# Operand roles of queries and keys in the first attention's score matmuls

A Trainium2 kernel in raw Bass, reviewed for correctness before it was run.

## The reference

~~~python
import numpy as np
import jax
import jax.numpy as jnp
def _softmax(x, axis=-1):
    return jax.nn.softmax(x, axis=axis)
def _gelu(x):
    return jax.nn.gelu(x, approximate=True)
def _silu(x):
    return jax.nn.silu(x)
def _sigmoid(x):
    return jax.nn.sigmoid(x)
def _layernorm(x, axis=-1, eps=1e-05):
    m = jnp.mean(x, axis=axis, keepdims=True)
    v = jnp.var(x, axis=axis, keepdims=True)
    return (x - m) / jnp.sqrt(v + eps)
def _scatter_add(tgt, idx, src, axis=0):
    return tgt.at[idx].add(src)
def _segment_sum(src, seg, n):
    return jax.ops.segment_sum(src, seg, n)
kernel_name = 'mk_vit_tower_d1_tok_img768_r4_277655'
def setup_inputs(seed: int=0):
    np.random.seed(seed)
    _w = jnp.asarray
    def _rec_inputs():
        import jax
        import jax.numpy as jnp
        _rk = jax.random.key(seed)
        x = -0.000356955 + 1 * jax.random.normal(jax.random.fold_in(_rk, 1), (64, 3, 96, 96), jnp.float32)
        return x
    x = _rec_inputs()
    def _L0_tok_setup():
        import jax, jax.numpy as jnp
        import numpy as np
        IMAGE_SIZE = 224
        PATCH = 16
        HIDDEN = 192
        C = 3
        key = jax.random.key(seed)
        k1, k2, k3 = jax.random.split(key, 3)
        img = jax.random.normal(k1, (128, C, IMAGE_SIZE, IMAGE_SIZE), dtype=jnp.float32)
        d_in = C * PATCH * PATCH
        bound = 1.0 / np.sqrt(d_in)
        W = jax.random.uniform(k2, (HIDDEN, d_in), jnp.float32, -bound, bound)
        b = jax.random.uniform(k3, (HIDDEN,), jnp.float32, -bound, bound)
        return {'img': img, 'W': W, 'b': b}
    _L0_tok_all = _L0_tok_setup()
    _L0_tok_in = {k: v for k, v in _L0_tok_all.items() if k in ('W', 'b')}
    del _L0_tok_all
    def _L0_attn_setup():
        import jax, jax.numpy as jnp
        import numpy as np
        D_MODEL = 192
        N_HEAD = 12
        D_HEAD = D_MODEL // N_HEAD
        N_CTX = 512
        ROPE_BASE = float(N_CTX)
        SCALE = 1
        EPS = 1e-06
        def _rope_tables(seq_len):
            inv_freq = 1.0 / ROPE_BASE ** (jnp.arange(0, D_HEAD, 2, dtype=jnp.float32) / D_HEAD)
            t = jnp.arange(seq_len, dtype=jnp.float32)
            freqs = jnp.outer(t, inv_freq)
            return (jnp.cos(freqs), jnp.sin(freqs))
        def _rmsnorm(x, g):
            return x * jax.lax.rsqrt(jnp.mean(x * x, axis=-1, keepdims=True) + EPS) * g
        def _apply_rope(x, cos, sin):
            d = D_HEAD // 2
            x1, x2 = (x[..., :d], x[..., d:])
            c = cos[None, :, None, :]
            s = sin[None, :, None, :]
            return jnp.concatenate([x1 * c + x2 * s, -x1 * s + x2 * c], axis=-1)
        key = jax.random.key(seed)
        ks = jax.random.split(key, 10)
        sd = 1.0 / np.sqrt(D_MODEL)
        x = jax.random.normal(ks[0], (2, N_CTX, D_MODEL), jnp.float32)
        Wq = jax.random.uniform(ks[1], (D_MODEL, D_MODEL), jnp.float32, -sd, sd)
        bq = jax.random.uniform(ks[2], (D_MODEL,), jnp.float32, -sd, sd)
        Wk = jax.random.uniform(ks[3], (D_MODEL, D_MODEL), jnp.float32, -sd, sd)
        bk = jax.random.uniform(ks[4], (D_MODEL,), jnp.float32, -sd, sd)
        Wv = jax.random.uniform(ks[5], (D_MODEL, D_MODEL), jnp.float32, -sd, sd)
        bv = jax.random.uniform(ks[6], (D_MODEL,), jnp.float32, -sd, sd)
        Wo = jax.random.uniform(ks[7], (D_MODEL, D_MODEL), jnp.float32, -sd, sd)
        g = 1.0 + 0.1 * jax.random.normal(ks[8], (D_HEAD,), jnp.float32)
        return {'x': x, 'Wq': Wq, 'bq': bq, 'Wk': Wk, 'bk': bk, 'Wv': Wv, 'bv': bv, 'Wo': Wo, 'g': g}
    _L0_attn_all = _L0_attn_setup()
    _L0_attn_in = {k: v for k, v in _L0_attn_all.items() if k in ('Wq', 'bq', 'Wk', 'bk', 'Wv', 'bv', 'Wo', 'g')}
    del _L0_attn_all
    def _L0_ffn_setup():
        import jax, jax.numpy as jnp
        import numpy as np
        DIM = 192
        NUM_HEADS = 12
        HEAD_DIM = DIM // NUM_HEADS
        SCALE = HEAD_DIM ** (-0.5)
        NUM_EXPERTS = 8
        RANK = 16
        ALPHA = 32
        TOPK = 2
        SCALING = ALPHA / RANK
        B, S = (8, 256)
        key = jax.random.key(seed)
        ks = jax.random.split(key, 12)
        d, e, r = (DIM, NUM_EXPERTS, RANK)
        inp = {'x': jax.random.normal(ks[0], (B, S, d), jnp.float32), 'Wg': jax.random.normal(ks[1], (e, d), jnp.float32) * 0.02, 'bg': jax.random.normal(ks[2], (e,), jnp.float32) * 0.02, 'Wqkv': jax.random.normal(ks[3], (3 * d, d), jnp.float32) * 0.02, 'bqkv': jax.random.normal(ks[4], (3 * d,), jnp.float32) * 0.02, 'Wproj': jax.random.normal(ks[5], (d, d), jnp.float32) * 0.02, 'bproj': jax.random.normal(ks[6], (d,), jnp.float32) * 0.02, 'A': jax.random.normal(ks[7], (e, r, d), jnp.float32) * 0.05, 'ba': jax.random.normal(ks[8], (e, r), jnp.float32) * 0.02, 'Bm': jax.random.normal(ks[9], (e, 3 * d, r), jnp.float32) * 0.05, 'bb': jax.random.normal(ks[10], (e, 3 * d), jnp.float32) * 0.02}
        return inp
    _L0_ffn_all = _L0_ffn_setup()
    _L0_ffn_in = {k: v for k, v in _L0_ffn_all.items() if k in ('Wg', 'bg', 'Wqkv', 'bqkv', 'Wproj', 'bproj', 'A', 'ba', 'Bm', 'bb')}
    del _L0_ffn_all
    return {'x': x, 'L0_tok_W': _L0_tok_in['W'], 'L0_tok_b': _L0_tok_in['b'], 'L0_attn_Wq': _L0_attn_in['Wq'], 'L0_attn_bq': _L0_attn_in['bq'], 'L0_attn_Wk': _L0_attn_in['Wk'], 'L0_attn_bk': _L0_attn_in['bk'], 'L0_attn_Wv': _L0_attn_in['Wv'], 'L0_attn_bv': _L0_attn_in['bv'], 'L0_attn_Wo': _L0_attn_in['Wo'], 'L0_attn_g': _L0_attn_in['g'], 'L0_ffn_Wg': _L0_ffn_in['Wg'], 'L0_ffn_bg': _L0_ffn_in['bg'], 'L0_ffn_Wqkv': _L0_ffn_in['Wqkv'], 'L0_ffn_bqkv': _L0_ffn_in['bqkv'], 'L0_ffn_Wproj': _L0_ffn_in['Wproj'], 'L0_ffn_bproj': _L0_ffn_in['bproj'], 'L0_ffn_A': _L0_ffn_in['A'], 'L0_ffn_ba': _L0_ffn_in['ba'], 'L0_ffn_Bm': _L0_ffn_in['Bm'], 'L0_ffn_bb': _L0_ffn_in['bb']}
def reference(x, L0_tok_W, L0_tok_b, L0_attn_Wq, L0_attn_bq, L0_attn_Wk, L0_attn_bk, L0_attn_Wv, L0_attn_bv, L0_attn_Wo, L0_attn_g, L0_ffn_Wg, L0_ffn_bg, L0_ffn_Wqkv, L0_ffn_bqkv, L0_ffn_Wproj, L0_ffn_bproj, L0_ffn_A, L0_ffn_ba, L0_ffn_Bm, L0_ffn_bb):
    import jax
    import jax.numpy as jnp
    def _L0_tok_ref(img, W, b):
        import jax, jax.numpy as jnp
        import numpy as np
        IMAGE_SIZE = 224
        PATCH = 16
        HIDDEN = 192
        C = 3
        B, Cc, H, Wd = img.shape
        hp, wp = (H // PATCH, W // PATCH if False else Wd // PATCH)
        hp = H // PATCH
        x = img.reshape(B, Cc, hp, PATCH, wp, PATCH)
        x = x.transpose(0, 2, 4, 1, 3, 5)
        x = x.reshape(B, hp * wp, Cc * PATCH * PATCH)
        return jnp.einsum('bld,hd->blh', x, W) + b
    def _L0_attn_ref(x, Wq, bq, Wk, bk, Wv, bv, Wo, g):
        import jax, jax.numpy as jnp
        import numpy as np
        D_MODEL = 192
        N_HEAD = 12
        D_HEAD = D_MODEL // N_HEAD
        N_CTX = 512
        ROPE_BASE = float(N_CTX)
        SCALE = 1
        EPS = 1e-06
        def _rope_tables(seq_len):
            inv_freq = 1.0 / ROPE_BASE ** (jnp.arange(0, D_HEAD, 2, dtype=jnp.float32) / D_HEAD)
            t = jnp.arange(seq_len, dtype=jnp.float32)
            freqs = jnp.outer(t, inv_freq)
            return (jnp.cos(freqs), jnp.sin(freqs))
        def _rmsnorm(x, g):
            return x * jax.lax.rsqrt(jnp.mean(x * x, axis=-1, keepdims=True) + EPS) * g
        def _apply_rope(x, cos, sin):
            d = D_HEAD // 2
            x1, x2 = (x[..., :d], x[..., d:])
            c = cos[None, :, None, :]
            s = sin[None, :, None, :]
            return jnp.concatenate([x1 * c + x2 * s, -x1 * s + x2 * c], axis=-1)
        B, S, _ = x.shape
        q = (x @ Wq.T + bq).reshape(B, S, N_HEAD, D_HEAD)
        k = (x @ Wk.T + bk).reshape(B, S, N_HEAD, D_HEAD)
        v = (x @ Wv.T + bv).reshape(B, S, N_HEAD, D_HEAD)
        cos, sin = _rope_tables(S)
        q = _apply_rope(_rmsnorm(q, g), cos, sin)
        k = _apply_rope(_rmsnorm(k, g), cos, sin)
        scores = jnp.einsum('bqhd,bkhd->bhqk', q, k)
        causal = jnp.tril(jnp.ones((S, S), dtype=x.dtype))
        pattern = jnp.square(scores / D_HEAD) * causal
        z = jnp.einsum('bhqk,bkhd->bqhd', pattern, v).reshape(B, S, D_MODEL)
        return z @ Wo.T * SCALE
    def _L0_ffn_ref(x, Wg, bg, Wqkv, bqkv, Wproj, bproj, A, ba, Bm, bb):
        import jax, jax.numpy as jnp
        import numpy as np
        DIM = 192
        NUM_HEADS = 12
        HEAD_DIM = DIM // NUM_HEADS
        SCALE = HEAD_DIM ** (-0.5)
        NUM_EXPERTS = 8
        RANK = 16
        ALPHA = 32
        TOPK = 2
        SCALING = ALPHA / RANK
        B, S = (8, 256)
        b, s, d = x.shape
        t = b * s
        xf = x.reshape(t, d)
        probs = jax.nn.softmax(xf @ Wg.T + bg, axis=-1)
        top_w, top_idx = jax.lax.top_k(probs, TOPK)
        combine = jnp.zeros((t, NUM_EXPERTS), x.dtype).at[jnp.arange(t)[:, None], top_idx].add(top_w)
        h = jnp.einsum('td,erd->ter', xf, A) + ba
        hw = h * combine[:, :, None]
        delta = jnp.einsum('ter,eor->to', hw, Bm) + combine @ bb
        delta = delta * SCALING
        qkv = xf @ Wqkv.T + bqkv + delta
        qkv = qkv.reshape(b, s, 3, NUM_HEADS, HEAD_DIM)
        qkv = jnp.transpose(qkv, (2, 0, 3, 1, 4))
        q, k, v = (qkv[0], qkv[1], qkv[2])
        attn = jax.nn.softmax(jnp.einsum('bhsd,bhtd->bhst', q, k) * SCALE, axis=-1)
        out = jnp.einsum('bhst,bhtd->bhsd', attn, v)
        out = jnp.transpose(out, (0, 2, 1, 3)).reshape(b, s, d)
        return out @ Wproj.T + bproj
    h = _L0_tok_ref(x, L0_tok_W, L0_tok_b)
    h = h + _L0_attn_ref(_layernorm(h, axis=-1), L0_attn_Wq, L0_attn_bq, L0_attn_Wk, L0_attn_bk, L0_attn_Wv, L0_attn_bv, L0_attn_Wo, L0_attn_g)
    h = h + _L0_ffn_ref(_layernorm(h, axis=-1), L0_ffn_Wg, L0_ffn_bg, L0_ffn_Wqkv, L0_ffn_bqkv, L0_ffn_Wproj, L0_ffn_bproj, L0_ffn_A, L0_ffn_ba, L0_ffn_Bm, L0_ffn_bb)
    return h
_drawn_inputs = setup_inputs
def setup_inputs(seed=0):
    import zlib
    import numpy as np
    out = dict(_drawn_inputs(seed))
    spreads = {}
    factors = {'L0_attn_bq': 2.869,
     'L0_attn_bk': 2.908,
     'L0_ffn_Wg': 8.0,
     'L0_ffn_bg': 8.0,
     'L0_ffn_bqkv': 6.944,
     'L0_ffn_A': 8.0,
     'L0_ffn_ba': 8.0,
     'L0_ffn_Bm': 8.0,
     'L0_ffn_bb': 8.0,
     'L0_ffn_bproj': 8.0}
    for name, (base, spread) in spreads.items():
        noise = np.random.default_rng([zlib.crc32(name.encode()), seed]).standard_normal(out[name].shape)
        drawn = base * np.exp(spread * noise) if base else spread * noise
        out[name] = jnp.asarray(drawn.astype(out[name].dtype))
    for name, factor in factors.items():
        out[name] = (out[name] * factor).astype(out[name].dtype)
    return out
~~~

## The kernel before

This version gave wrong values:

~~~text
output 0 (64, 36, 192): relative error 9.802e-01 (under 2e-2 is asked for); farthest at (44, 31, 158): 17.368160247802734 for -16.69814682006836
~~~

Parts that the change does not touch are left out, as marked.

~~~python
import concourse.bass as bass
from concourse import mybir
from contextlib import ExitStack
def vit_tower(nc, x_tiles, w_tok, b_tok, w_qkv1, w_o1, g_rows, rope_rows, causal_keep,
              w_gate, w_qkv2, w_lora, w_proj, b_proj, image_rows, identity, out):
    fp32 = mybir.dt.float32
    fp32r = mybir.dt.float32r
    ALU = mybir.AluOpType
    ACT = mybir.ActivationFunctionType
    AX = mybir.AxisListType
    TILES, P, CK, T = x_tiles.shape
    D = w_tok.shape[2]
    H = 12
    DH = D // H
    HALF = DH // 2
    D2 = D - P
    SLOT = 64
    PAIR = P // SLOT
    GROUPS = H // PAIR
    GR = 2
    HR = GR * PAIR
    ROUNDS = H // HR
    VSLOT = 32
    VSTRIPS = P // VSLOT
    VGROUPS = H // VSTRIPS
    E = 8
    R = w_lora.shape[0]
    RANK = R // E
    SPLIT = 3 * DH
    KX = SPLIT + 3
    LN_EPS = 1e-5
    RMS_EPS = 1e-6
    LORA_SCALE = 2.0
    SM_SCALE = DH ** -0.5
    STAGES = 5
    with ExitStack() as ctx:
        def sb(name, shape, dtype=fp32):
            return ctx.enter_context(nc.sbuf_tensor(name, shape, dtype))
        def bank(name):
            return ctx.enter_context(nc.psum_tensor(name, [P, 512], fp32))
        def sem(name):
            return ctx.enter_context(nc.semaphore(name))
        tok_w = sb("tok_w", [P, CK, D])
        tok_b = sb("tok_b", [T, D])
        qkv1_w0 = sb("qkv1_w0", [P, 3 * D])
        qkv1_w1 = sb("qkv1_w1", [D2 + 1, 3 * D])
        o1_w = sb("o1_w", [P, VGROUPS, D])
        gate_w0 = sb("gate_w0", [P, R + E])
        gate_w1 = sb("gate_w1", [D2 + 1, R + E])
        qkv2_w0 = sb("qkv2_w0", [P, 3 * D])
        qkv2_w1 = sb("qkv2_w1", [D2 + 1 + E, 3 * D])
        lora_w = sb("lora_w", [R, 3 * D])
        proj_w0 = sb("proj_w0", [P, D])
        proj_w1 = sb("proj_w1", [D2, D])
        proj_b = sb("proj_b", [T, D])
        ident = sb("ident", [P, P])
        keep = sb("keep", [T, T])
        g_sb = sb("g_sb", [T, 2 * DH])
        rope_sb = sb("rope_sb", [T, 2 * DH])
        rope = sb("rope", [T, 2 * DH])
        minus_half = sb("minus_half", [T, 2 * H])
        x_sb = [sb(f"x_sb{i}", [P, CK, T]) for i in range(2)]
        out_sb = [sb(f"out_sb{i}", [T, D]) for i in range(2)]
        h0 = [sb(f"h0_{i}", [T, D]) for i in range(2)]
        qk1 = [sb(f"qk1_{i}", [T, 2 * H, DH]) for i in range(2)]
        v1 = [sb(f"v1_{i}", [T, H, VSLOT]) for i in range(2)]
        h1 = [sb(f"h1_{i}", [T, D]) for i in range(2)]
        h1b = [sb(f"h1b_{i}", [T, D]) for i in range(2)]
        v2 = [sb(f"v2_{i}", [T, H, VSLOT]) for i in range(2)]
        stat0 = sb("stat0", [T, 6])
        mv0 = sb("mv0", [T, 2])
        var0 = sb("var0", [T, 1])
        rstd0 = sb("rstd0", [T, 1])
        xn = sb("xn", [T, 2 * P])
        xnT = sb("xnT", [P, 2, T])
        sq = sb("sq", [T, 2 * H, DH])
        ss = sb("ss", [T, 2 * H])
        ms = sb("ms", [T, 2 * H])
        rms = sb("rms", [T, 2 * H])
        qkn = sb("qkn", [T, 2 * H, DH])
        own = sb("own", [T, 2 * H, DH])
        other = sb("other", [T, 2 * H, DH])
        qkr = sb("qkr", [T, 2 * H, DH])
        slot1 = sb("slot1", [T, 2 * H, SLOT], fp32r)
        q1T = sb("q1T", [P, GROUPS, T], fp32r)
        k1T = sb("k1T", [P, GROUPS, PAIR, T], fp32r)
        pat = sb("pat", [T, H, T])
        z1T = sb("z1T", [P, VGROUPS, T])
        stat1 = sb("stat1", [T, 6])
        mv1 = sb("mv1", [T, 2])
        var1 = sb("var1", [T, 1])
        rstd1 = sb("rstd1", [T, 1])
        xc = sb("xc", [T, 2 * P])
        x2T = sb("x2T", [P, 2, T])
        nmax = sb("nmax", [T, 1])
        ex = sb("ex", [T, 2 * E])
        exsum = sb("exsum", [T, 1])
        rsum = sb("rsum", [T, 1])
        lora_scale = sb("lora_scale", [T, 1])
        top = sb("top", [T, E])
        top2 = sb("top2", [T, E])
        rest = sb("rest", [T, 2 * E])
        picked = sb("picked", [T, E])
        hw = sb("hw", [T, E, RANK])
        catT = sb("catT", [P, 2, T])
        slot2 = sb("slot2", [T, 2 * H, SLOT], fp32r)
        q2T = sb("q2T", [P, GROUPS, T], fp32r)
        k2T = sb("k2T", [P, GROUPS, PAIR, T], fp32r)
        smax = sb("smax", [T, H])
        prob = sb("prob", [T, H, T])
        probT = sb("probT", [T, H, T])
        zsT = sb("zsT", [P, VGROUPS, T])
        rden = sb("rden", [T, H])
        z2 = sb("z2", [T, H, DH])
        z2T = sb("z2T", [P, 2, T])
        banks = [bank(f"bank{i}") for i in range(8)]
        ps_zs = banks[0][0:T, 0:H * VSLOT]
        ps_z2T = banks[0][:, 0:2 * T]
        ps_y2 = banks[0][0:T, 0:D]
        ps_tok = banks[0][0:T, 0:D]
        ps_xnT = banks[0][:, D:D + 2 * T]
        ps_qk1 = banks[2][0:T, 0:2 * D]
        ps_gate = banks[2][0:T, 0:R + E]
        ps_qk2 = banks[2][0:T, 0:2 * D]
        ps_v1 = banks[1][0:T, 0:D]
        ps_x2T = banks[1][:, D:D + 2 * T]
        ps_v2 = banks[7][0:T, 0:D]
        ps_slot1T = [banks[b][:, 0:2 * GR * T] for b in (3, 4, 3)]
        ps_s1 = [banks[b][0:T, 0:HR * T] for b in (4, 3, 4)]
        ps_z1T = banks[3][:, 0:VGROUPS * T]
        ps_y1 = banks[4][0:T, 0:D]
        ps_slot2T = [banks[b][:, 0:2 * GR * T] for b in (5, 6, 5)]
        ps_s2 = [banks[b][0:T, 0:HR * T] for b in (6, 5, 6)]
        ps_pT = [banks[b][0:T, 0:HR * T] for b in (7, 5, 6)]
# ... lines 135 to 139 left out
        slots_in = sem("slots_in")
        zeros_set = sem("zeros_set")
        fills_set = sem("fills_set")
        rope_set = sem("rope_set")
# ... lines 144 to 220 left out
        WEIGHTS = 9
        CONSTS = 3
# ... lines 223 to 237 left out
        FIRST = 6
        STEPS = TILES + STAGES - 1
# ... lines 240 to 279 left out
        def _(pe):
# ... lines 281 to 306 left out
            def project_qk1(s):
                if not s.began(0, 1):
                    pe.wait_ge(qkv1_in, 16 * 2)
                pe.wait_ge(xnT_copied, s.upto(0))
                if s.began(2, 1):
                    pe.wait_ge(slot2_set, s.upto(2, 1))
                if s.began(2):
                    pe.wait_ge(hw_set, s.upto(2))
                c = slice(0, 2 * D)
                nc.tensor.matmul(ps_qk1, xnT[:, 0, :], qkv1_w0[:, c], start=True, stop=False)
                nc.tensor.matmul(ps_qk1, xnT[0:D2 + 1, 1, :], qkv1_w1[:, c],
                                 start=False, stop=True).then_inc(qk1_done, 1)
            def project_v1(s):
                if not s.began(0, 1):
                    pe.wait_ge(qkv1_in, 16 * 2)
                pe.wait_ge(xnT_copied, s.upto(0))
                if s.began(2):
                    pe.wait_ge(x2T_copied, s.upto(2))
                c = slice(2 * D, 3 * D)
                nc.tensor.matmul(ps_v1, xnT[:, 0, :], qkv1_w0[:, c], start=True, stop=False)
                nc.tensor.matmul(ps_v1, xnT[0:D2 + 1, 1, :], qkv1_w1[:, c],
                                 start=False, stop=True).then_inc(v1_done, 1)
            def turn_slot1(s, i):
                pe.wait_ge(slot1_set, s.upto(1))
                if i == 0 and s.began(1, 1):
                    pe.wait_ge(z1T_copied, s.upto(1, 1))
                if i == 1 and s.began(1, 1):
                    pe.wait_ge(h1_set, s.upto(1, 1))
                if i == 2:
                    pe.wait_ge(slot1T_copied[0], s.upto(1))
                for part in range(2):
                    for g in range(GR):
                        p = part * H + PAIR * (i * GR + g)
                        src = slot1[:, p:p + PAIR, :].bitcast(fp32).rearrange("t h d -> t (h d)")
                        c = (part * GR + g) * T
                        mm = transpose(ps_slot1T[i][:, c:c + T], src)
                mm.then_inc(slot1T_done[i], 1)
            def scores1(s, i):
                pe.wait_ge(slot1T_copied[i], s.upto(1))
                if i == 0:
                    pe.wait_ge(slot1T_copied[1], s.upto(1))
                elif i == 1:
                    pe.wait_ge(slot1T_copied[2], s.upto(1))
                else:
                    pe.wait_ge(square_set[0], s.upto(1))
                for g in range(GR):
                    mm = nc.tensor.matmul(ps_s1[i][:, g * PAIR * T:(g + 1) * PAIR * T],
                                          q1T[:, i * GR + g, :],
                                          k1T[:, i * GR + g, :, :].rearrange("p h t -> p (h t)"),
                                          start=True, stop=True)
                mm.then_inc(s1_done[i], 1)
            def values1(s):
                pe.wait_ge(square_set[1], s.upto(1))
                for i in range(ROUNDS):
                    pe.wait_ge(pat_set[i], s.upto(1))
                    for h in range(i * HR, (i + 1) * HR):
                        g, j = h // VSTRIPS, h % VSTRIPS
                        mm = nc.tensor.matmul(ps_z1T[j * VSLOT:(j + 1) * VSLOT, g * T:(g + 1) * T],
                                              v1[s.par(1)][:, h, :], pat[:, h, :],
                                              start=True, stop=True)
                mm.then_inc(z1T_done, 1)
            def output1(s):
                if not s.began(1, 1):
                    pe.wait_ge(weights_in, 16 * WEIGHTS)
                pe.wait_ge(z1T_copied, s.upto(1))
                pe.wait_ge(square_set[2], s.upto(1))
                for g in range(VGROUPS):
                    mm = nc.tensor.matmul(ps_y1, z1T[:, g, :], o1_w[:, g, :],
                                          start=(g == 0), stop=(g == VGROUPS - 1))
                mm.then_inc(y1_done, 1)
            def turn_x2(s):
                pe.wait_ge(xc_set, s.upto(2))
                if s.began(2, 1):
                    pe.wait_ge(catT_copied, s.upto(2, 1))
                pe.wait_ge(v1_copied, s.upto(1))
                for c in range(2):
                    mm = transpose(ps_x2T[:, c * T:(c + 1) * T], xc[:, c * P:(c + 1) * P])
                mm.then_inc(x2T_done, 1)
            def gate(s):
                if not s.began(2, 1):
                    pe.wait_ge(weights_in, 16 * WEIGHTS)
                pe.wait_ge(x2T_copied, s.upto(2))
                if s.began(2, 1):
                    pe.wait_ge(slot2_set, s.upto(2, 1))
                pe.wait_ge(qk1_copied, s.upto(1))
                nc.tensor.matmul(ps_gate, x2T[:, 0, :], gate_w0[:, :], start=True, stop=False)
                nc.tensor.matmul(ps_gate, x2T[0:D2 + 1, 1, :], gate_w1[:, :],
                                 start=False, stop=True).then_inc(gate_done, 1)
            def turn_cat(s):
                pe.wait_ge(combine_set, s.upto(2))
                pe.wait_ge(hw_set, s.upto(2))
                pe.wait_ge(v1_copied, s.upto(0))
                transpose(ps_x2T[:, 0:T], xc[:, P:2 * P])
                transpose(ps_x2T[:, T:2 * T], hw[:, :, :].rearrange("t e r -> t (e r)"))\
                    .then_inc(catT_done, 1)
            def project_qk2(s):
# ... lines 403 to 420 left out
            def turn_slot2(s, i):
# ... lines 422 to 428 left out
                for part in range(2):
                    for g in range(GR):
                        p = part * H + PAIR * (i * GR + g)
                        src = slot2[:, p:p + PAIR, :].bitcast(fp32).rearrange("t h d -> t (h d)")
                        c = (part * GR + g) * T
                        mm = transpose(ps_slot2T[i][:, c:c + T], src)
                mm.then_inc(slot2T_done[i], 1)
            def scores2(s, i):
# ... lines 437 to 441 left out
                else:
                    pe.wait_ge(shift_set[0], s.upto(3))
                for g in range(GR):
                    mm = nc.tensor.matmul(ps_s2[i][:, g * PAIR * T:(g + 1) * PAIR * T],
                                          q2T[:, i * GR + g, :],
                                          k2T[:, i * GR + g, :, :].rearrange("p h t -> p (h t)"),
                                          start=True, stop=True)
                mm.then_inc(s2_done[i], 1)
# ... lines 450 to 496 left out
                if s0: turn_xn(s)
                if s1: scores1(s, 1)
                if s3: scores2(s, 2)
                if s1: scores1(s, 2)
                if s3: turn_prob(s, 0)
                if s0: project_qk1(s); project_v1(s)
                if s3: turn_prob(s, 1)
                if s2: turn_cat(s); project_qk2(s); project_v2(s)
                if s1: values1(s)
                if s3: turn_prob(s, 2)
                if s1: output1(s)
                if s3: values2(s)
            run(pe, step)
        @block.scalar
        def _(act):
            copy = nc.scalar.copy
            def copy_xnT(s):
                act.wait_ge(xnT_done, s.upto(0))
                copy(xnT[:, :, :], ps_xnT.rearrange("p (c t) -> p c t", c=2)).then_inc(xnT_copied, 1)
            def copy_qk1(s):
                act.wait_ge(qk1_done, s.upto(0))
                if s.began(0, 2):
                    act.wait_ge(qkn_set, s.upto(0, 2))
                copy(qk1[s.par(0)][:, :, :].rearrange("t h d -> t (h d)"), ps_qk1).then_inc(qk1_copied, 1)
            def copy_v1(s):
                act.wait_ge(v1_done, s.upto(0))
                if s.began(0, 2):
                    act.wait_ge(z1T_done, s.upto(0, 2))
                copy(v1[s.par(0)][:, :, 0:DH], ps_v1.rearrange("t (h d) -> t h d", d=DH)).then_inc(v1_copied, 1)
            def high_parts(slot, src, out_sem):
                q, k = slot[:, 0:H, :], slot[:, H:2 * H, :]
                for dst, part in ((q[:, :, 0:DH], 0), (q[:, :, 2 * DH:3 * DH], 0),
                                  (k[:, :, 0:DH], 1), (k[:, :, DH:2 * DH], 1)):
                    op = copy(dst, src[:, part * H:(part + 1) * H, :])
                op.then_inc(out_sem, 1)
            def high1(s):
                act.wait_ge(qkr_set, s.upto(0))
                if s.began(0, 1):
                    act.wait_ge(slot1T_done[1], s.upto(0, 1))
                    act.wait_ge(slot1T_done[2], s.upto(0, 1))
                high_parts(slot1, qkr[:, :, :], high1_set)
            def copy_slot1T(s, i):
                act.wait_ge(slot1T_done[i], s.upto(1))
                if s.began(1, 1):
                    act.wait_ge(s1_done[i], s.upto(1, 1))
                parts = ps_slot1T[i].rearrange("p (c g t) -> p c g t", c=2, g=GR)
                groups = slice(i * GR, (i + 1) * GR)
                copy(q1T[:, groups, :], parts[:, 0])
                for h in range(PAIR):
                    rows = slice(h * SLOT, (h + 1) * SLOT)
                    op = copy(k1T[rows, groups, h, :], parts[rows, 1])
                op.then_inc(slot1T_copied[i], 1)
            def squares(s, g):
                act.wait_ge(s1_done[g], s.upto(1))
                if g < 2:
                    if s.began(1, 1):
                        act.wait_ge(z1T_done, s.upto(1, 1))
                nc.scalar.activation(pat[:, g * HR:(g + 1) * HR, :],
                                     ps_s1[g].rearrange("t (h k) -> t h k", h=HR),
                                     ACT.Square, scale=1.0 / DH).then_inc(square_set[g], 1)
            def copy_z1T(s):
                act.wait_ge(z1T_done, s.upto(1))
                copy(z1T[:, :, :], ps_z1T.rearrange("p (g t) -> p g t", g=VGROUPS)).then_inc(z1T_copied, 1)
            def copy_x2T(s):
                act.wait_ge(x2T_done, s.upto(2))
                if s.began(2, 1):
                    act.wait_ge(qk2_done, s.upto(2, 1))
                if s.began(2, 1):
                    act.wait_ge(v2_done, s.upto(2, 1))
                copy(x2T[:, :, :], ps_x2T.rearrange("p (c t) -> p c t", c=2)).then_inc(x2T_copied, 1)
            def router_exp(s):
                act.wait_ge(nmax_set, s.upto(2))
                if s.began(2, 1):
                    act.wait_ge(picked_set, s.upto(2, 1))
                nc.scalar.activation(ex[:, 0:E], ps_gate[:, R:R + E], ACT.Exp, bias=nmax[:, 0:1],
                                     accum_out=exsum[:, 0:1]).then_inc(ex_set, 1)
            def copy_catT(s):
                act.wait_ge(catT_done, s.upto(2))
                copy(catT[:, :, :], ps_x2T.rearrange("p (c t) -> p c t", c=2)).then_inc(catT_copied, 1)
            def high2(s):
                act.wait_ge(qk2_done, s.upto(2))
                if s.began(3):
                    act.wait_ge(slot2T_done[1], s.upto(3))
                    act.wait_ge(slot2T_done[2], s.upto(3))
                high_parts(slot2, ps_qk2.rearrange("t (h d) -> t h d", d=DH), high2_set)
            def copy_v2(s):
                act.wait_ge(v2_done, s.upto(2))
                if s.began(2, 2):
                    act.wait_ge(zsT_done, s.upto(2, 2))
                copy(v2[s.par(2)][:, :, 0:DH], ps_v2.rearrange("t (h d) -> t h d", d=DH))\
                    .then_inc(v2_copied, 1)
            def copy_slot2T(s, i):
                act.wait_ge(slot2T_done[i], s.upto(3))
                if s.began(3, 1):
                    act.wait_ge(s2_done[i], s.upto(3, 1))
                parts = ps_slot2T[i].rearrange("p (c g t) -> p c g t", c=2, g=GR)
                groups = slice(i * GR, (i + 1) * GR)
                copy(q2T[:, groups, :], parts[:, 0])
                for h in range(PAIR):
                    rows = slice(h * SLOT, (h + 1) * SLOT)
                    op = copy(k2T[rows, groups, h, :], parts[rows, 1])
                op.then_inc(slot2T_copied[i], 1)
            def probs(s, g):
# ... lines 600 to 602 left out
            def copy_probT(s, g):
                act.wait_ge(pT_done[g], s.upto(3))
                if s.began(3, 1):
                    act.wait_ge(zsT_done, s.upto(3, 1))
                copy(probT[:, g * HR:(g + 1) * HR, :],
                     ps_pT[g].rearrange("t (h k) -> t h k", h=HR)).then_inc(pT_copied[g], 1)
            def copy_zsT(s):
                act.wait_ge(zsT_done, s.upto(3))
                if s.began(3, 1):
                    act.wait_ge(zs_done, s.upto(3, 1))
                copy(zsT[:, :, :], ps_zsT.rearrange("p (g t) -> p g t", g=VGROUPS)).then_inc(zsT_copied, 1)
            def copy_z2T(s):
                act.wait_ge(z2T_done, s.upto(4))
                copy(z2T[:, 0, :], ps_z2T[:, 0:T])
                copy(z2T[0:D2, 1, :], ps_z2T[0:D2, T:2 * T]).then_inc(z2T_copied, 1)
            def step(s):
                s0, s1, s2, s3, s4 = (s.works(k) for k in range(STAGES))
# ... lines 620 to 642 left out
            for i in range(2):
                act.dma_start(slot2[:, i * H:(i + 1) * H, SPLIT:SLOT].bitcast(fp32), image_rows[:, i]).then_inc(slots_in, 16)
            act.wait_ge(zeros_set, 10)
            act.wait_ge(slots_in, 16 * 2)
            run(act, step)
        @block.vector
        def _(dve):
# ... lines 650 to 737 left out
                nc.vector.tensor_tensor(h1[s.par(1)][:, :], ps_y1, h0[s.par(1)][:, :], ALU.add)\
                    .then_inc(h1_set, 1)
            def router_max(s):
                dve.wait_ge(gate_done, s.upto(2))
                nc.vector.tensor_reduce(nmax[:, :], ps_gate[:, R:R + E], AX.X, ALU.max, negate=True)\
                    .then_inc(nmax_set, 1)
            def route(s):
                dve.wait_ge(ex_set, s.upto(2))
                nc.vector.reciprocal(rsum[:, :], exsum[:, :]).then_inc(rsum_set, 1)
                nc.vector.max(top[:, :], ex[:, 0:E]).then_inc(top_set, 1)
                dve.wait_ge(top_set, s.upto(2))
                nc.vector.tensor_copy(top2[:, 0:2], top[:, 0:2]).then_inc(top2_set, 1)
                dve.wait_ge(rsum_set, s.upto(2))
                dve.wait_ge(top2_set, s.upto(2))
                nc.vector.tensor_scalar(lora_scale[:, :], rsum[:, :], LORA_SCALE, None, ALU.mult)\
                    .then_inc(scale_set, 1)
                nc.vector.match_replace(rest[:, :], top2[:, :], ex[:, :], 0.0).then_inc(rest_set, 1)
                dve.wait_ge(rest_set, s.upto(2))
                nc.vector.tensor_tensor(picked[:, :], ex[:, 0:E], rest[:, 0:E], ALU.subtract)\
                    .then_inc(picked_set, 1)
                dve.wait_ge(picked_set, s.upto(2))
                dve.wait_ge(scale_set, s.upto(2))
                dve.wait_ge(x2T_done, s.upto(2))
                nc.vector.tensor_scalar(xc[:, D + 1:D + 1 + E], picked[:, :], lora_scale[:, 0:1], None,
                                        ALU.mult).then_inc(combine_set, 1)
                dve.wait_ge(combine_set, s.upto(2))
                nc.vector.tensor_tensor(
                    hw[:, :, :], ps_gate[:, 0:R].rearrange("t (e r) -> t e r", e=E),
                    xc[:, D + 1:D + 1 + E].unsqueeze(2).broadcast_to([T, E, RANK]),
                    ALU.mult).then_inc(hw_set, 1)
            def shift(s, g):
                dve.wait_ge(s2_done[g], s.upto(3))
                heads = slice(g * HR, (g + 1) * HR)
                scores = ps_s2[g].rearrange("t (h k) -> t h k", h=HR)
                nc.vector.tensor_reduce(smax[:, heads], scores, AX.X, ALU.max).then_inc(smax_set[g], 1)
                dve.wait_ge(smax_set[g], s.upto(3))
                if s.began(3, 1):
                    dve.wait_ge(pT_done[g], s.upto(3, 1))
                nc.vector.tensor_tensor(prob[:, heads, :], scores,
                                        smax[:, heads].unsqueeze(2).broadcast_to([T, HR, T]),
                                        ALU.subtract).then_inc(shift_set[g], 1)
            def copy_slot1T(s, i):
                dve.wait_ge(slot1T_done[i], s.upto(1))
                if s.began(1, 1):
                    dve.wait_ge(s1_done[i], s.upto(1, 1))
                parts = ps_slot1T[i].rearrange("p (c g t) -> p c g t", c=2, g=GR)
                groups = slice(i * GR, (i + 1) * GR)
                nc.vector.tensor_copy(q1T[:, groups, :], parts[:, 0])
                for h in range(PAIR):
                    rows = slice(h * SLOT, (h + 1) * SLOT)
                    op = nc.vector.tensor_copy(k1T[rows, groups, h, :], parts[rows, 1])
                op.then_inc(slot1T_copied[i], 1)
            def mask(s, g):
                dve.wait_ge(square_set[g], s.upto(1))
                heads = pat[:, g * HR:(g + 1) * HR, :]
                nc.vector.tensor_tensor(heads, heads, keep[:, :].unsqueeze(1).broadcast_to([T, HR, T]),
                                        ALU.mult).then_inc(pat_set[g], 1)
            def copy_probT(s, g):
                dve.wait_ge(pT_done[g], s.upto(3))
                if s.began(3, 1):
                    dve.wait_ge(zsT_done, s.upto(3, 1))
                nc.vector.tensor_copy(probT[:, g * HR:(g + 1) * HR, :],
                                      ps_pT[g].rearrange("t (h k) -> t h k", h=HR))\
                    .then_inc(pT_copied[g], 1)
            def divide(s):
                dve.wait_ge(zs_done, s.upto(4))
                z = ps_zs.rearrange("t (h d) -> t h d", d=VSLOT)
                nc.vector.reciprocal(rden[:, :], z[:, :, DH]).then_inc(rden_set, 1)
                dve.wait_ge(rden_set, s.upto(4))
                nc.vector.tensor_tensor(z2[:, :, :], z[:, :, 0:DH],
                                        rden[:, :].unsqueeze(2).broadcast_to([T, H, DH]),
                                        ALU.mult).then_inc(z2_set, 1)
            def residual2(s):
                dve.wait_ge(y2_done, s.upto(4))
                dve.wait_ge(h1b_set, s.upto(4))
                if s.began(4, 1):
                    dve.wait_ge(out_stored, s.upto(4, 1) * 16)
                nc.vector.tensor_tensor(out_sb[s.par(4)][:, :], ps_y2, h1b[s.par(4)][:, :], ALU.add)\
                    .then_inc(out_set, 1)
            def step(s):
                s0, s1, s2, s3, s4 = (s.works(k) for k in range(STAGES))
                if s4: divide(s)
                if s0: embed(s); stats0(s)
                if s2: router_max(s)
                if s0: moments0(s)
                if s1: copy_slot1T(s, 1)
                if s2: route(s)
                if s3: shift(s, 0)
                if s0: normalize0(s)
                if s3: shift(s, 1)
                if s4: residual2(s)
                if s3: shift(s, 2)
                if s1: mask(s, 2)
                if s3: copy_probT(s, 1)
                if s0: head_sums(s)
                if s2: low2(s)
                if s0: head_norm(s); rotate(s)
                if s1: residual1(s); stats1(s)
                if s0: add_halves(s)
                if s1: moments1(s); normalize1(s)
                if s0: low1(s)
            dve.wait_ge(zeros_set, 10)
            nc.vector.memset(xn[:, D:D + 1], 1.0)
            nc.vector.memset(xc[:, D:D + 1], 1.0)
# ... lines 842 to 849 left out
            run(dve, step)
        @block.gpsimd
        def _(pool):
            def rstd0_(s):
                pool.wait_ge(var0_set, s.upto(0))
                if s.began(0, 1):
                    pool.wait_ge(xn_set, s.upto(0, 1))
                nc.gpsimd.tensor_tensor(rstd0[:, :], var0[:, :], minus_half[:, 0:1], ALU.pow)\
                    .then_inc(rstd0_set, 1)
            def rstd1_(s):
                pool.wait_ge(var1_set, s.upto(1))
                if s.began(1, 1):
                    pool.wait_ge(xc_set, s.upto(1, 1))
                nc.gpsimd.tensor_tensor(rstd1[:, :], var1[:, :], minus_half[:, 0:1], ALU.pow)\
                    .then_inc(rstd1_set, 1)
            def square_qk(s):
                pool.wait_ge(qk1_copied, s.upto(0))
                if s.began(0, 1):
                    pool.wait_ge(ss_set, s.upto(0, 1))
                q = qk1[s.par(0)][:, :, :]
                nc.gpsimd.tensor_tensor(sq[:, :, :], q, q, ALU.mult).then_inc(sq_set, 1)
            def rms_(s):
                pool.wait_ge(ms_set, s.upto(0))
                if s.began(0, 1):
                    pool.wait_ge(qkn_set, s.upto(0, 1))
                nc.gpsimd.tensor_tensor(rms[:, :], ms[:, :], minus_half[:, :], ALU.pow)\
                    .then_inc(rms_set, 1)
            def own_half(s):
                pool.wait_ge(qkn_set, s.upto(0))
                if s.began(0, 1):
                    pool.wait_ge(qkr_set, s.upto(0, 1))
                nc.gpsimd.tensor_tensor(own[:, :, :], qkn[:, :, :],
                                        rope[:, 0:DH].unsqueeze(1).broadcast_to([T, 2 * H, DH]),
                                        ALU.mult).then_inc(own_set, 1)
            def mask(s, g):
                pool.wait_ge(square_set[g], s.upto(1))
                heads = pat[:, g * HR:(g + 1) * HR, :]
                nc.gpsimd.tensor_tensor(heads, heads, keep[:, :].unsqueeze(1).broadcast_to([T, HR, T]),
                                        ALU.mult).then_inc(pat_set[g], 1)
            def add_bias(s):
                if not s.began(2, 1):
                    pool.wait_ge(weights_in, 16 * WEIGHTS)
                pool.wait_ge(h1_set, s.upto(2))
                if s.began(2, 2):
                    pool.wait_ge(out_set, s.upto(2, 2))
                nc.gpsimd.tensor_tensor(h1b[s.par(2)][:, :], h1[s.par(2)][:, :], proj_b[:, :], ALU.add)\
                    .then_inc(h1b_set, 1)
            def step(s):
                s0, s1, s2, _, _ = (s.works(k) for k in range(STAGES))
                if s0: rstd0_(s)
                if s1: mask(s, 0); mask(s, 1)
                if s0: square_qk(s); rms_(s); own_half(s)
                if s1: rstd1_(s)
                if s2: add_bias(s)
            for z in v1 + v2:
                nc.gpsimd.memset(z[:, :, :], 0.0).then_inc(zeros_set, 1)
            for z in (xn, xc):
                nc.gpsimd.memset(z[:, :], 0.0).then_inc(zeros_set, 1)
            nc.gpsimd.memset(slot1[:, :, :].bitcast(fp32), 0.0).then_inc(zeros_set, 1)
            nc.gpsimd.memset(minus_half[:, :], -0.5).then_inc(zeros_set, 1)
            for kT in (k1T, k2T):
                nc.gpsimd.memset(kT[:, :, :, :].bitcast(fp32), 0.0).then_inc(zeros_set, 1)
            pool.wait_ge(zeros_set, 10)
            pool.wait_ge(rope_set, 1)
            run(pool, step)
def kernel(**inputs):
    import numpy as np
    import concourse.bacc as bacc
    from concourse.bass_utils import run_bass_kernel_spmd
    IMG, C, SIDE, PATCH, PER_TILE = 64, 3, 96, 16, 3
    H, DH, D, BASE = 12, 16, 192, 512.0
    N = SIDE // PATCH
    S = N * N
    TILES = -(-IMG // PER_TILE)
    T = PER_TILE * S
    x = np.asarray(inputs["x"])
    starts = [min(PER_TILE * t, IMG - PER_TILE) for t in range(TILES)]
    xt = x.reshape(IMG, C, N, PATCH, N, PATCH).transpose(1, 3, 5, 0, 2, 4).reshape(-1, 128, IMG, S)
    x_tiles = np.stack([xt[:, :, a:a + PER_TILE] for a in starts])
    x_tiles = x_tiles.transpose(0, 2, 1, 3, 4).reshape(TILES, 128, -1, T)
    g = {n: np.asarray(a) for n, a in inputs.items() if n != "x"}
    row = lambda n: g[n].reshape(1, -1)
    w_tok = g["L0_tok_W"].T.reshape(-1, 128, D).transpose(1, 0, 2)
    w_qkv1 = np.concatenate([np.concatenate([g["L0_attn_W" + c].T for c in "qkv"], 1),
                             np.concatenate([row("L0_attn_b" + c) for c in "qkv"], 1)], 0)
    a = g["L0_ffn_A"].reshape(-1, D)
    w_gate = np.concatenate([np.concatenate([a.T, g["L0_ffn_Wg"].T], 1),
                             np.concatenate([row("L0_ffn_ba"), row("L0_ffn_bg")], 1)], 0)
    w_qkv2 = np.concatenate([g["L0_ffn_Wqkv"].T, row("L0_ffn_bqkv"), g["L0_ffn_bb"]], 0)
    w_lora = g["L0_ffn_Bm"].transpose(0, 2, 1).reshape(-1, 3 * D)
    w_o1 = np.zeros((4, 32, H // 4, D), np.float32)
    w_o1[:, 0:DH] = g["L0_attn_Wo"].T.reshape(H // 4, 4, DH, D).transpose(1, 2, 0, 3)
    gain = g["L0_attn_g"]
    g_rows = np.concatenate([gain, gain[DH // 2:], gain[:DH // 2]]).reshape(1, -1)
    inv = (1.0 / BASE ** (np.arange(0, DH, 2, dtype=np.float32) / DH)).astype(np.float32)
    at = np.arange(T)
    freqs = np.outer((at % S).astype(np.float32), inv).astype(np.float32)
    cos, sin = np.cos(freqs), np.sin(freqs)
    rope_rows = np.concatenate([cos, cos, sin, -sin], 1).astype(np.float32)
    same = (at[:, None] // S) == (at[None, :] // S)
    causal_keep = (same & (at[:, None] <= at[None, :])).astype(np.float32)
    image = (at[:, None] // S == np.arange(PER_TILE)[None, :]).astype(np.float32)
    image_rows = np.zeros((T, 2, H, 64 - 3 * DH), np.float32)
    image_rows[:, 0, :, 0:PER_TILE] = image[:, None, :]
    image_rows[:, 1, :, 0:PER_TILE] = (1.0 - image[:, None, :]) * np.float32(-2.0 ** 99)
    identity = np.eye(128, dtype=np.float32)
    nc = bacc.Bacc("TRN2", target_bir_lowering=False, num_devices=1)
    arrays = dict(x_tiles=x_tiles, w_tok=w_tok, b_tok=row("L0_tok_b"), w_qkv1=w_qkv1,
                  w_o1=w_o1.reshape(128, H // 4, D), g_rows=g_rows, rope_rows=rope_rows,
# ... lines 959 to 962 left out
    args = {n: nc.dram_tensor("in_" + n, v.shape, mybir.dt.from_np(v.dtype), kind="ExternalInput").ap()
            for n, v in arrays.items()}
    args["out"] = nc.dram_tensor("out_h", (TILES, T, D), mybir.dt.float32, kind="ExternalOutput").ap()
# ... lines 966 to 971 left out
~~~

## The change

The first attention now computes its scores with keys on the output partitions and queries along the free axis. The transposed keys become the compact stationary operand `k1T`. The transposed queries become the zero-padded, per-head block operand `q1T` that streams through the array. The squared and masked pattern can then go straight into the value matmul, which contracts over keys, with no extra transpose.

~~~diff
--- before.py
+++ after.py
@@ -81,10 +81,10 @@
         own = sb("own", [T, 2 * H, DH])
         other = sb("other", [T, 2 * H, DH])
         qkr = sb("qkr", [T, 2 * H, DH])
         slot1 = sb("slot1", [T, 2 * H, SLOT], fp32r)
-        q1T = sb("q1T", [P, GROUPS, T], fp32r)
-        k1T = sb("k1T", [P, GROUPS, PAIR, T], fp32r)
+        k1T = sb("k1T", [P, GROUPS, T], fp32r)
+        q1T = sb("q1T", [P, GROUPS, PAIR, T], fp32r)
         pat = sb("pat", [T, H, T])
         z1T = sb("z1T", [P, VGROUPS, T])
         stat1 = sb("stat1", [T, 6])
         mv1 = sb("mv1", [T, 2])
@@ -350,10 +350,10 @@
                 else:
                     pe.wait_ge(square_set[0], s.upto(1))
                 for g in range(GR):
                     mm = nc.tensor.matmul(ps_s1[i][:, g * PAIR * T:(g + 1) * PAIR * T],
-                                          q1T[:, i * GR + g, :],
-                                          k1T[:, i * GR + g, :, :].rearrange("p h t -> p (h t)"),
+                                          k1T[:, i * GR + g, :],
+                                          q1T[:, i * GR + g, :, :].rearrange("p h t -> p (h t)"),
                                           start=True, stop=True)
                 mm.then_inc(s1_done[i], 1)
             def values1(s):
                 pe.wait_ge(square_set[1], s.upto(1))
@@ -540,12 +540,12 @@
                 if s.began(1, 1):
                     act.wait_ge(s1_done[i], s.upto(1, 1))
                 parts = ps_slot1T[i].rearrange("p (c g t) -> p c g t", c=2, g=GR)
                 groups = slice(i * GR, (i + 1) * GR)
-                copy(q1T[:, groups, :], parts[:, 0])
+                copy(k1T[:, groups, :], parts[:, 1])
                 for h in range(PAIR):
                     rows = slice(h * SLOT, (h + 1) * SLOT)
-                    op = copy(k1T[rows, groups, h, :], parts[rows, 1])
+                    op = copy(q1T[rows, groups, h, :], parts[rows, 0])
                 op.then_inc(slot1T_copied[i], 1)
             def squares(s, g):
                 act.wait_ge(s1_done[g], s.upto(1))
                 if g < 2:
@@ -781,12 +781,12 @@
                 if s.began(1, 1):
                     dve.wait_ge(s1_done[i], s.upto(1, 1))
                 parts = ps_slot1T[i].rearrange("p (c g t) -> p c g t", c=2, g=GR)
                 groups = slice(i * GR, (i + 1) * GR)
-                nc.vector.tensor_copy(q1T[:, groups, :], parts[:, 0])
+                nc.vector.tensor_copy(k1T[:, groups, :], parts[:, 1])
                 for h in range(PAIR):
                     rows = slice(h * SLOT, (h + 1) * SLOT)
-                    op = nc.vector.tensor_copy(k1T[rows, groups, h, :], parts[rows, 1])
+                    op = nc.vector.tensor_copy(q1T[rows, groups, h, :], parts[rows, 0])
                 op.then_inc(slot1T_copied[i], 1)
             def mask(s, g):
                 dve.wait_ge(square_set[g], s.upto(1))
                 heads = pat[:, g * HR:(g + 1) * HR, :]
@@ -906,10 +906,10 @@
             for z in (xn, xc):
                 nc.gpsimd.memset(z[:, :], 0.0).then_inc(zeros_set, 1)
             nc.gpsimd.memset(slot1[:, :, :].bitcast(fp32), 0.0).then_inc(zeros_set, 1)
             nc.gpsimd.memset(minus_half[:, :], -0.5).then_inc(zeros_set, 1)
-            for kT in (k1T, k2T):
-                nc.gpsimd.memset(kT[:, :, :, :].bitcast(fp32), 0.0).then_inc(zeros_set, 1)
+            for wide in (q1T, k2T):
+                nc.gpsimd.memset(wide[:, :, :, :].bitcast(fp32), 0.0).then_inc(zeros_set, 1)
             pool.wait_ge(zeros_set, 10)
             pool.wait_ge(rope_set, 1)
             run(pool, step)
 def kernel(**inputs):
~~~

## The check

The check is the build for the chip, then a run in the instruction-level simulator with its race detector on. The run must end, and the outputs must be finite and agree with the reference within bounds. The ways it can end:

A. it passes
B. a data race: two accesses to the same memory (SBUF, PSUM or DRAM) that nothing orders, a PSUM bank conflict among them
C. a semaphore race: a wait that different increments can meet, or an increment or clear that is not ordered with a wait and can change what the wait sees
D. deadlock or hang: instructions wait on each other for ever, whether the build finds the cycle, the simulator stops, or the run times out
E. NaN or inf turns up in an output or on the way
F. wrong values: finite, but they differ from the reference by more than the check allows
G. a read of memory that was never written or still holds another tile's data, or an access out of bounds
H. the build refuses the kernel: no space, an operand or instruction that the hardware rules do not allow, or a check of the builder such as low-precision accumulation
I. the chip stops the program with an error

## The review, before the run

**Orientation, the point of the change.** The Trainium skill's TensorE page defines a matmul as `lhsT.T @ rhs`, contracting over partitions. `values1` computes `v1[s.par(1)][:, h, :]` against `pat[:, h, :]`. The partitions of `v1` are tokens acting as keys, so `pat` must be [key, head, query].

Before, `q1T` was stationary, so `ps_s1` came out as [query, (h key)] and the value matmul summed over queries. Now `k1T[:, i * GR + g, :]` is stationary and `q1T` moves, which gives [key, (h query)]. The host mask `same & (at[:, None] <= at[None, :])` has rows ≤ columns, so it means key ≤ query only in the new layout. The old version would have used (q_j·k_i)² in place of (q_i·k_j)². That disturbs h1, then the routing and the sharp second softmax, so a relative error near 1 is plausible from this cause alone.

**Head separation.** Each pair occupies rows 0–63 and 64–127. `k1T` gets all 128 rows from `parts[:, 1]`. `q1T[rows, groups, h, :]` gets only its own head's rows from `parts[rows, 0]`. The off-diagonal blocks must be zero, and the memset loop now covers `(q1T, k2T)`. `k1T` needs no fill because every row and column is copied over three rounds of two groups, which is all six groups.

The index c=0 is q and c=1 is k, from `c = (part * GR + g) * T` with `part * H`. Both copy helpers, on ACT and on DVE, were changed alike.

**Split product.** q holds high, low, high and k holds high, high, low over 48 rows, giving hh + lh + hl. This is unaffected by which side is stationary. Rows 48–63 of `slot1` are zero.

**Shapes.** Stationary is [128, 108] and moving is [128, 216], as before. Two groups fill 432 of 512 fp32 columns in a bank. SBUF use is unchanged because only the two shapes traded places. Dtypes stay fp32r, written by copies as before.

**Semaphores.** `zeros_set` has 4 (v1, v2) + 2 (xn, xc) + 1 (slot1) + 1 (minus_half) + 2 (wide) = 10 increments. ACT, DVE and Pool each wait for 10. No other count moves.

**Ordering.**
- Rewriting `q1T` and `k1T` on the next tile waits on `s1_done[i]` of the previous tile.
- `scores1` waits on `slot1T_copied[i]`, which is carried by the last copy.
- Bank 4 is shared by round 1's transposes and round 0's scores, and `scores1` waits on `slot1T_copied[1]` for it. Bank 3 is treated likewise through `slot1T_copied[2]`.
- `values1` reuses bank 3 after `square_set[1]`, and `output1` reuses bank 4 after `square_set[2]`.

These regions and instructions match the earlier version, which ran through to a value comparison. No new race, hang or build refusal is introduced.

**Downstream of the pattern.** z1T is [j·32+d, g, query] with h = 4g + j. `w_o1` is laid out as (4, 32, 3, D) from `reshape(H // 4, 4, DH, D).transpose(1, 2, 0, 3)`, so it agrees. Columns 16–31 of `v1` are zero.

**Second attention.** It keeps q stationary, which is right there: softmax runs over keys on the free axis and `turn_prob` transposes afterwards. The image term is 0 within an image and −2^99 across images, so cross-image probabilities vanish.

**Other layouts read and found consistent.** These are the token patch order, the bias rows, the rope and gain products, the LoRA scale on both `hw` and the `bb` rows, and the overlapping last tile start of 61.

**Least trust.** The remaining risk is a second value fault in the omitted parts (`low1`, `low2`, `project_qk2`, output gathering) that the earlier large error could have hidden. Large second-attention logits also make the result sensitive, though the split products keep score errors near fp32 level. Nothing visible supports such a fault.

Chances: A 0.89, B 0.01, C 0.01, D 0.01, E 0.01, F 0.05, G 0.01, H 0.01, I 0.00.

Forecast: A

## The result

The version passed the check.

## Why

The two runs decide the main point. The version before ended with a relative error of 9.802e-01. The version after differs only in which side is stationary, with the tiles, copies and fill that follow from it, and it passed.

**Orientation.** The first operand of the matmul sets the output partitions, and the second sets the output columns. `values1` contracts over partitions, with `v1[s.par(1)][:, h, :]` against `pat[:, h, :]`, so the rows of `pat` must be keys. With `k1T[:, i * GR + g, :]` first they are.

Before, apart from the scale and the mask, entry (p, n) of `pat` was (q_p·k_n)² instead of (q_n·k_p)². The host mask `(at[:, None] <= at[None, :])` was already written for key rows and query columns, so it kept the right positions over the wrong values. Every number stayed finite and no shape was wrong.

Transposing the mask alone would not have helped. The value matmul would still have summed over queries.

**Zero blocks.** The moving tile holds two heads side by side, and each head's block must be zero on the other head's 64 rows. `copy(q1T[rows, groups, h, :], parts[rows, 0])` writes only a head's own rows. The rest comes from `for wide in (q1T, k2T)`. Had `q1T` been left out of that loop, `zeros_set` would have stopped at nine and the waits for ten would never have been met. With that count lowered to match, the matmul would have read bytes that nothing had written.

`k1T` needs no fill. `copy(k1T[:, groups, :], parts[:, 1])` covers all 128 rows, and three rounds of two groups cover all six groups.

**Both copy helpers.** The vector engine's step runs `copy_slot1T(s, 1)`, and the scalar engine has a helper of the same name. Both were changed. A helper left in the old form would have addressed tiles of the other shape. With the names traded but the indices 0 and 1 of `parts` left as they were, the compact stationary tile would still have held queries, and `pat` would have kept its old layout.

**Sizes and counts.** T is 108. The stationary operand has 108 columns and the moving one 2 × 108 = 216. Two groups fill 432 of a bank's 512 columns. Each group is one matmul with `start=True, stop=True`, so no partial sum stays open across the two. `zeros_set` gets 4 + 2 + 1 + 1 + 2 = 10 increments, and the waits ask for 10.

**Banks 3 and 4 within a trip.**
- Round 0's scores go to bank 4 after `slot1T_copied[1]`.
- Round 1's scores go to bank 3 after `slot1T_copied[2]`.
- Round 2's scores go to bank 4 after `square_set[0]`.
- The values take bank 3 after `square_set[1]`, and the output product takes bank 4 after `square_set[2]`.

Across trips, `turn_slot1` waits for `z1T_copied` before it uses bank 3 and for `h1_set` before bank 4. The operand tiles are rewritten only after `s1_done[i]` of the earlier trip. None of these lines changed, and the run found no race.

**Not settled.** The pass shows agreement within 2e-2, not the size of the remaining error. The change was not run in parts, so what each slip above would do is read from the code, not run.

## On a chip

The Trainium skill's PSUM page says that two engines in one bank and quadrant at once raise an error and can return wrong data, so the waits around banks 3 and 4 matter there as well. By the lines printed those waits hold. Nothing shown measures the fp32r matmuls' accuracy, or any run of this kernel, on a chip.

## The review in hindsight

The forecast was right. The deciding step was to read the consumer first: "The partitions of `v1` are tokens acting as keys, so `pat` must be [key, head, query]." The host mask then served as a second witness, since it fits only that layout. The review also asked whether this one cause could explain an error near 1, and the pass bears that out.

It then followed what the swap entails: the fill, both copy helpers, the full coverage of `k1T` and the count of ten.

One gap is real but did no harm. For reuse of banks 3 and 4 in the next trip, the review leaned on the likeness to the earlier version and did not name the waits. They are in `turn_slot1`, on `z1T_copied` for bank 3 and `h1_set` for bank 4. Naming them would have closed that point from the code itself.

## What to carry to other kernels

In a chain of matmuls, start from the one that consumes the scores: the axis it contracts over must be the partition axis of its input, and, where no transpose stands between the two, this fixes which operand of the earlier matmul is stationary. Check the mask against the same layout, since a mask that fits does not show that the values under it do. When two operands trade roles, follow the zero fill, every engine's copy helper and the tile shapes along with the matmul call.
